# A change to a kernel

A Trainium2 kernel in raw Bass. Each change is traced through the code before it is run; then its result is given, and at the end why.

## The inputs

From the reference program:

~~~python
kernel_name = 'mk_dlrm_tower_d1_rec_r8_5b49fd'
~~~

The reference program's inputs, by name, type and shape:

~~~text
dense_ctx: float32 [512, 16]
ids: int32 [512, 32]
tbl_0: float32 [12500, 64]
tbl_1: float32 [125000, 64]
tbl_2: float32 [1000, 64]
tbl_3: float32 [12500, 64]
tbl_4: float32 [125000, 64]
tbl_5: float32 [1250, 64]
tbl_6: float32 [12500, 64]
tbl_7: float32 [1250, 64]
tbl_8: float32 [12500, 64]
tbl_9: float32 [125000, 64]
tbl_10: float32 [1250, 64]
tbl_11: float32 [1000, 64]
tbl_12: float32 [1000, 64]
tbl_13: float32 [1000, 64]
tbl_14: float32 [12500, 64]
tbl_15: float32 [1000, 64]
tbl_16: float32 [1250, 64]
tbl_17: float32 [1250, 64]
tbl_18: float32 [12500, 64]
tbl_19: float32 [1250, 64]
tbl_20: float32 [12500, 64]
tbl_21: float32 [1000, 64]
tbl_22: float32 [1250, 64]
tbl_23: float32 [1250, 64]
tbl_24: float32 [12500, 64]
tbl_25: float32 [1000, 64]
tbl_26: float32 [1000, 64]
tbl_27: float32 [1000, 64]
tbl_28: float32 [1250, 64]
tbl_29: float32 [1000, 64]
tbl_30: float32 [1000, 64]
tbl_31: float32 [1000, 64]
W_top1: float32 [272, 512]
b_top1: float32 [512]
W_top2: float32 [512, 256]
b_top2: float32 [256]
W_top3: float32 [256, 1]
L0_rec_W0: float32 [128, 1024]
L0_rec_b0: float32 [128]
L0_rec_W1: float32 [128, 2048]
L0_rec_b1: float32 [128]
L0_rec_W2: float32 [128, 2048]
L0_rec_b2: float32 [128]
~~~

## The kernel

This version passes the check below.

~~~python
from contextlib import ExitStack
import concourse.bass as bass
from concourse import mybir
FP32 = mybir.dt.float32
INT32 = mybir.dt.int32
ALU = mybir.AluOpType
ACT = mybir.ActivationFunctionType
B, NF, K = 512, 32, 64
C = 64
P = 128
Q = 32
DENSE = 16
BANK = 512
GROUPS = B // P
TILES = 8
SMP = 2 * TILES
STEPS = B // SMP
PAIRS = STEPS // 2
QUARTERS = 4
FQ = NF // QUARTERS
HF = NF // 2
D_COLS, L_COLS = 160, 128
X_AT = D_COLS + L_COLS
HALF = X_AT + HF
PROD = X_AT
BLOCKS = PROD // Q
ROW = 40
SHIFT = (0, 12, 24, 16)
SLOTS = 2 * D_COLS
A_COLS = L_COLS + HF
NS = NF + 1
W_SEQUENCE = ("w1d",) * 4 + ("x0",) + ("w0t",) * 3 + ("w1h",) * 2 + ("x1",) + ("w0z",) * 4 + ("v",) + ("x2",) \
    + ("d",) + ("w2c",) * 4 + ("x3",)
W_BANKS = sum(w[0] != "x" for w in W_SEQUENCE)
NTH = [W_SEQUENCE[:k].count(w) for k, w in enumerate(W_SEQUENCE)]
NSMALL = 9
NLATE = 3
T_BY_ACT, T_BY_DVE = (0, 2, 4, 6, 7), (1, 3, 5)
NA, ND = len(T_BY_ACT), len(T_BY_DVE)
LOOKUP_PAIRS = (GROUPS - 1) * QUARTERS // 2
HALF_B = B // 2
def dlrm_tower(nc, dense_ctx, ids, tables, W_top1, b_top1, W_top2, b_top2, W_top3,
               W0, b0, W1, b1, W2, b2, y_out):
    ctx = ExitStack()
    with ctx:
        def sb(name, shape, dt=FP32):
            return ctx.enter_context(nc.sbuf_tensor(name, shape, dt))
        def ps(name, shape):
            return ctx.enter_context(nc.psum_tensor(name, shape, FP32))
        def sem(name):
            return ctx.enter_context(nc.semaphore(name))
        X_flat = sb("X", [P, B // 2 * NF])
        X_fields = X_flat[:, :].rearrange("p (t f) -> p t f", f=NF)
        X_halves = X_flat[:, :].rearrange("p (u f) -> p u f", f=HF)
        G1_all = X_flat[:, :].rearrange("p (n y s) -> p n y s", n=STEPS, s=SMP)
        prod = sb("prod", [P, 2 * SMP * HALF])
        by_tile = [prod[:, :].rearrange("p (e t v c) -> p e t v c", e=2, v=2, c=HALF)[:, e] for e in range(2)]
        by_half = [p.rearrange("p t v c -> p (t v) c") for p in by_tile]
        fields = sb("fields", [P, 2, TILES, NS])
        PT = sb("PT", [P, SMP * PROD])
        PT_blocks = PT[:, :].rearrange("p (t b r) -> p t b r", t=TILES, r=Q)
        T_flat = sb("T_sb", [P, SLOTS * SMP])
        T_slots = T_flat[:, :].rearrange("p (c s) -> p c s", s=SMP)
        G2_flat = sb("G2_sb", [P, HF * B])
        G2_sb = G2_flat[:, :].rearrange("p (y b) -> p y b", y=HF)
        G2_parts = sb("G2_parts", [P, 2, HF * SMP])
        E_q = sb("E_q", [P, FQ, K])
        H_sb = sb("H_sb", [P, 2 * BANK])
        H_T = sb("H_T", [P, TILES, C])
        W1d = sb("W1d", [P, NF, C])
        W1h = sb("W1h", [P, HF, C])
        W2c = sb("W2c", [P, HF, P])
        W0T = sb("W0T", [P, 2 * BLOCKS, C])
        W0z = sb("W0z", [P, NF, C])
        V_T = sb("V_T", [P, 4, P])
        kept = sb("kept", [P, STEPS, NS * 4])
        b1_all = sb("b1_all", [P, C])
        ident = sb("ident", [P, P])
        ids_0 = sb("ids_0", [P, NF], INT32)
        ids_g = sb("ids_g", [P, NF], INT32)
        Wt3 = sb("Wt3", [P, 2])
        dT = sb("dT", [DENSE, B])
        b0_col = sb("b0_col", [P, 1])
        zb = sb("zb", [P, 3])
        zb64 = sb("zb64", [P, 3])
        bt1 = sb("bt1", [P, 4])
        bt2 = sb("bt2", [P, 2])
        E_0 = G2_flat[:, 0:NF * K].rearrange("p (z k) -> p z k", z=NF)
        W1_raw = G2_flat[:, 2048:4096].rearrange("p (i z) -> p i z", z=NF)
        W2_raw = G2_flat[:, 4096:6144].rearrange("p (i z) -> p i z", z=NF)
        W0_raw = G2_flat[:, 6144:7168].rearrange("p (i z) -> p i z", z=NF)
        W2_b1 = T_flat[:, 0:2048].rearrange("p (i z) -> p i z", z=NF)
        W0_sym = T_flat[0:C, 2048:2048 + 2 * PROD]
        d_raw = T_flat[:, 2624:2624 + GROUPS * DENSE].rearrange("p (g d) -> p g d", g=GROUPS)
        V_raw = T_flat[:, 2752:2752 + NF]
        Wt1 = prod[:, 0:1024].rearrange("p (a n) -> p a n", a=2)
        Wt2 = prod[:, 1024:2048].rearrange("p (a n) -> p a n", a=4)
        Wt1d = prod[0:DENSE, 2048:2560]
        zA = T_flat[:, 0:512]
        zB = T_flat[:, 512:1024]
        h1 = T_flat[:, 1024:3072].rearrange("p (m b) -> p m b", m=4)
        h2 = T_flat[:, 3072:4096].rearrange("p (m b) -> p m b", m=2)
        y_sb = T_flat[0:1, 4096:4608]
        psT = ps("psT", [P, 4, BANK])
        psX = ps("psX", [P, 4, BANK])
        small_in, late_in = sem("small_in"), sem("late_in")
        b1_in = sem("b1_in")
        w0_in, w1_in, w2_in, d_in = sem("w0_in"), sem("w1_in"), sem("w2_in"), sem("d_in")
        zeroed = sem("zeroed")
        v_products, v_raw = sem("v_products"), sem("v_raw")
        ids0_in, idsg_in = sem("ids0_in"), sem("idsg_in")
        identity = sem("identity")
        w0_sym = sem("w0_sym")
        zb_ready = sem("zb_ready")
        w_tr, w_evac = sem("w_tr"), sem("w_evac")
        first_rows = [sem(f"first_rows{q}") for q in range(QUARTERS)]
        rows_in = sem("rows_in")
        lookups_begun = sem("lookups_begun")
        x_tr = sem("x_tr")
        x_evac = [sem(f"x_evac{k}") for k in range(2)]
        px_ready, pt_ready = sem("px_ready"), sem("pt_ready")
        h_ready, h_evac, h_tr, ht_ready = sem("h_ready"), sem("h_evac"), sem("h_tr"), sem("ht_ready")
        t_ready, t_free = sem("t_ready"), sem("t_free")
        t_by_act, t_by_dve, t_stored = sem("t_by_act"), sem("t_by_dve"), sem("t_stored")
        g0_ready, g0_evac = sem("g0_ready"), sem("g0_evac")
        g1_sent = sem("g1_sent")
        turns = sem("turns")
        g2_ready, g2_copied, g2_added = sem("g2_ready"), sem("g2_copied"), sem("g2_added")
        z0_ready, z1_ready, z2_ready = sem("z0_ready"), sem("z1_ready"), sem("z2_ready")
        za_evac, zb_evac = sem("za_evac"), sem("zb_evac")
        h1_ready, h1_evac = sem("h1_ready"), sem("h1_evac")
        h2_ready, h2_evac = sem("h2_ready"), sem("h2_evac")
        y_ready, y_evac, y_sent = sem("y_ready"), sem("y_evac"), sem("y_sent")
        block = ctx.enter_context(nc.Block())
        def x_copy(copy, odd, bank, first_tile, first_field):
            rows = psX[C * odd:C * odd + C, bank, :].rearrange("p (a h s) -> p h s a", h=2, s=C)
            to = X_fields[:, bass.ds(first_tile, C), bass.ds(first_field + odd, FQ // 2, step=2)]
            for h in range(2):
                last = copy(to[C * h:C * h + C], rows[:, h])
            last.then_inc(x_evac[odd], 1)
        T_BANKS = [psT[:, 2:4], psX[:, 0:2], psX[:, 2:4], psT[:, 0:2], psT[:, 2:4], psX[:, 0:2], psT[:, 0:2], psT[:, 2:4]]
        def t_copy(copy, t):
            return copy(T_slots[:, :, 2 * t:2 * t + 2], T_BANKS[t][:, :, 0:SLOTS].rearrange("p h c -> p c h"))
        @block.sync
        def _(sp):
            sp.dma_start(ids_0[:, :], ids[0:P, :]).then_inc(ids0_in, 16)
            sp.dma_start(W1_raw.rearrange("p i z -> p (i z)"), W1).then_inc(w1_in, 16)
            sp.dma_start(W0_raw.rearrange("p i z -> p (i z)"), W0).then_inc(w0_in, 16)
            sp.dma_start(W2_raw.rearrange("p i z -> p (i z)"), W2).then_inc(w2_in, 16)
            sp.dma_start(d_raw, dense_ctx.rearrange("(g p) d -> p g d", p=P)).then_inc(d_in, 16)
            sp.dma_start(b1_all[:, :], b1[0:C].unsqueeze(0).broadcast_to([P, C])).then_inc(b1_in, 16)
            sp.dma_start(b0_col[0:C, :], b0[0:C].unsqueeze(1)).then_inc(small_in, 16)
            for r in (slice(0, C), slice(C, P)):
                sp.dma_start(zb[r, 0:1], b0[C:P].unsqueeze(1)).then_inc(small_in, 16)
                sp.dma_start(zb[r, 1:2], b1[C:P].unsqueeze(1)).then_inc(small_in, 16)
            sp.dma_start(zb[:, 2:3], b2.unsqueeze(1)).then_inc(small_in, 16)
            sp.dma_start(Wt3[:, :], W_top3.rearrange("(a p) o -> p (a o)", p=P),
                         allow_slow_non_contiguous=True).then_inc(small_in, 16)
            sp.dma_start(bt1[:, :], b_top1.rearrange("(m p) -> p m", p=P),
                         allow_slow_non_contiguous=True).then_inc(small_in, 16)
            sp.dma_start(bt2[:, :], b_top2.rearrange("(m p) -> p m", p=P),
                         allow_slow_non_contiguous=True).then_inc(small_in, 16)
            sp.sem_inc(t_free, 1)
            def keep_g1(n):
                sp.wait_ge(t_stored, n + 1)
                for v in range(2):
                    first = SMP * (D_COLS * v + L_COLS)
                    sp.dma_start(X_flat[C * v:C * v + C, bass.ds(n * (HF * SMP), HF * SMP)],
                                 T_flat[0:C, first:first + HF * SMP]).then_inc(g1_sent, 16)
                sp.wait_ge(g1_sent, 32 * (n + 1))
                sp.sem_inc(t_free, 1)
            with sp.Fori(0, STEPS - 1) as n:
                keep_g1(n)
            sp.dma_start(Wt1, W_top1[0:2 * P, :].rearrange("(a p) n -> p a n", p=P)).then_inc(late_in, 16)
            sp.dma_start(Wt1d, W_top1[2 * P:2 * P + DENSE, :]).then_inc(late_in, 16)
            sp.dma_start(Wt2, W_top2.rearrange("(a p) n -> p a n", p=P)).then_inc(late_in, 16)
            keep_g1(STEPS - 1)
            sp.wait_ge(y_evac, 1)
            sp.dma_start(y_out.rearrange("b o -> o b"), y_sb).then_inc(y_sent, 16)
            sp.wait_ge(y_sent, 16)
        @block.gpsimd
        def _(pool):
            nc.gpsimd.memset(ident[:, :], 0.0).then_inc(identity, 1)
            pool.wait_ge(identity, 1)
            nc.gpsimd.affine_select(out=ident[:, :], in_=ident[:, :], compare_op=ALU.not_equal, fill=1.0,
                                    base=0, pattern=[[-1, P]], channel_multiplier=1).then_inc(identity, 1)
            pool.wait_ge(ids0_in, 16)
            for z in range(NF):
                nc.gpsimd.indirect_dma_start(
                    out=E_0[:, z, :], out_offset=None, in_=tables[z],
                    in_offset=bass.IndirectOffsetOnAxis(ap=ids_0[:, z:z + 1], axis=0),
                ).then_inc(first_rows[z // FQ], 16)
            def lookups(g, q):
                if q == 0:
                    pool.wait_ge(x_tr, QUARTERS * g)
                    pool.sem_inc(lookups_begun, 1)
                    pool.dma_start(ids_g[:, :], ids[bass.ds(g * P, P), :]).then_inc(idsg_in, 16)
                    pool.wait_ge(idsg_in, 16 * g)
                else:
                    pool.wait_ge(x_tr, QUARTERS * g + q)
                pool.sem_inc(lookups_begun, 1)
                for z in range(FQ * q, FQ * q + FQ):
                    nc.gpsimd.indirect_dma_start(
                        out=E_q[:, z - FQ * q, :], out_offset=None, in_=tables[z],
                        in_offset=bass.IndirectOffsetOnAxis(ap=ids_g[:, z:z + 1], axis=0),
                    ).then_inc(rows_in, 16)
            with pool.Fori(1, GROUPS) as g:
                for q in range(QUARTERS):
                    lookups(g, q)
        @block.tensor
        def _(pe):
            mm = nc.tensor.matmul
            def transposed_to(out, rows, first, eye):
                n = rows.shape[1]
                return mm(out[first:first + n], rows, eye, start=True, stop=True, tile_position=(0, first))
            def x_transposes(rows, bank):
                for a in range(FQ // 2):
                    last = nc.tensor.transpose(psX[:, bank, P * a:P * a + P],
                                               rows[:, 2 * a:2 * a + 2, :].rearrange("s f k -> s (f k)"),
                                               ident[:, :])
                last.then_inc(x_tr, 1)
            def weight_bank(what, k, bank):
                if what == "w1d":
                    for zz in range(8):
                        for part in range(2):
                            last = transposed_to(bank[:, C * zz:C * zz + C], W1_raw[:, 0:C, 8 * k + zz], C * part,
                                                 ident[:, 0:C])
                if what == "w1h":
                    for zz in range(8):
                        for part in range(2):
                            last = transposed_to(bank[:, C * zz:C * zz + C], W1_raw[:, 0:C, HF * part + 8 * k + zz],
                                                 C * part, ident[:, C:P])
                if what == "w0t":
                    for b in range(8 * k, min(8 * k + 8, 2 * BLOCKS)):
                        for q in range(4):
                            last = transposed_to(bank[:, C * (b % 8):C * (b % 8) + C],
                                                 W0_sym[:, Q * b:Q * b + Q], Q * q, ident[0:C, 0:C])
                if what == "w0z":
                    for yy in range(8):
                        for j in range(4):
                            last = transposed_to(bank[:, C * yy:C * yy + C], W0_raw[:, :, 8 * k + yy], Q * j,
                                                 ident[:, C:P])
                if what == "v":
                    for j in range(4):
                        last = transposed_to(bank[:, 0:P], V_raw, Q * j, ident[:, :])
                if what == "d":
                    for g in range(GROUPS):
                        last = nc.tensor.transpose(bank[0:DENSE, P * g:P * g + P], d_raw[:, g, :], ident[:, :])
                if what == "w2c":
                    for a in range(4):
                        for part in range(2):
                            last = transposed_to(bank[:, P * a:P * a + P], W2_raw[:, 0:C, HF * part + 4 * k + a],
                                                 C * part, ident[:, :])
                last.then_inc(w_tr, 1)
            pe.wait_ge(identity, 2)
            banks = 0
            for place, what in enumerate(W_SEQUENCE):
                if what[0] == "x":
                    q = int(what[1])
                    pe.wait_ge(first_rows[q], 16 * FQ)
                    x_transposes(E_0[:, FQ * q:FQ * q + FQ, :], q)
                    continue
                if banks >= 4:
                    pe.wait_ge(w_evac, banks - 3)
                needs, value = {"w1d": (w1_in, 16), "w1h": (w1_in, 16), "w0t": (w0_sym, 1), "w0z": (w0_in, 16),
                                "v": (v_raw, 1), "d": (d_in, 16), "w2c": (w2_in, 16)}[what]
                pe.wait_ge(needs, value)
                weight_bank(what, NTH[place], psT[:, banks % 4, :])
                banks += 1
            def h_matmuls(m):
                pe.wait_ge(pt_ready, m + 1)
                pe.sem_inc(turns, 1)
                for blk in range(BLOCKS):
                    for q in range(4):
                        r = slice(Q * q, Q * q + Q)
                        for v in range(2):
                            last = mm(psX[C * v:C * v + C, q, 0:TILES * Q], W0T[r, BLOCKS * v + blk, :],
                                      PT_blocks[r, :, BLOCKS * v + blk, :],
                                      start=(blk == 0), stop=(blk == BLOCKS - 1), tile_position=(Q * q, C * v))
                last.then_inc(h_ready, 1)
            def h_transposes(m):
                pe.wait_ge(h_evac, m + 1)
                for t in range(TILES):
                    at = P * (t % 4)
                    last = nc.tensor.transpose(psX[:, t // 4, at:at + P], H_sb[:, P * t:P * t + P], ident[:, :])
                last.then_inc(h_tr, 1)
            def g0_matmuls(m, e):
                for t in range(TILES):
                    for h in range(2):
                        x = fields[C * h:C * h + C, e, t, :]
                        j, q = t % 4, t // 4
                        last = mm(psX[Q * j:Q * j + Q, 2 + h, NS * q:NS * (q + 1)], x[:, 0:NF], x,
                                  start=True, stop=True, tile_position=(C * h, Q * j))
                last.then_inc(g0_ready, 1)
            def t_matmuls(n, e):
                for t in range(TILES):
                    if t == 2:
                        pe.wait_ge(g0_evac, n + 1)
                    if t == 3:
                        pe.wait_ge(g2_copied, n + 1)
                    if t == 4:
                        pe.wait_ge(t_by_act, NA * n + 1)
                    if t in (5, 6):
                        pe.wait_ge(t_by_dve, ND * n + t - 4)
                    if t == 7:
                        pe.wait_ge(t_by_act, NA * n + 3)
                    pe.sem_inc(turns, 1)
                    for h in range(2):
                        r = slice(C * h, C * h + C)
                        weights = H_T[r, t, :]
                        out = T_BANKS[t][:, h, 0:SLOTS]
                        mm(out[0:C].rearrange("p (v c) -> p v c", v=2)[:, :, 0:A_COLS], weights,
                           by_tile[e][r, t, :, D_COLS:D_COLS + A_COLS], start=True, stop=True,
                           tile_position=(C * h, 0))
                        last = mm(out[C:P], weights, by_tile[e][r, t, :, 0:D_COLS], start=True, stop=True,
                                  tile_position=(C * h, C))
                    last.then_inc(t_ready, 1)
            def g2_matmuls(n, first, last_k):
                if first == 0:
                    pe.wait_ge(t_by_act, NA * (n + 1))
                    pe.wait_ge(t_by_dve, ND * (n + 1))
                    pe.sem_inc(t_stored, 1)
                low, high = slice(0, C), slice(C, P)
                cross = T_slots[low, :, :].rearrange("p (v c) s -> p v c s", v=2)[:, :, 0:L_COLS, :]
                for k in range(first, last_k):
                    start, stop = k == 0, k == HF - 1
                    mm(psT[low, 0, 0:HF * SMP], W1d[low, HF + k, :],
                       cross.rearrange("p v (z y) s -> p v z y s", y=HF)[:, :, :, k, :],
                       start=start, stop=stop, tile_position=(0, 0))
                    row = D_COLS * (k // 8) + HF * (k % 8)
                    mm(psT[high, 0, 0:HF * SMP], W1d[low, k, :], T_flat[low, SMP * row:SMP * (row + HF)],
                       start=start, stop=stop, tile_position=(0, C))
                    a, i = k // 4, k % 4
                    for v in range(2):
                        out = psT[C * v:C * v + C, 1, 0:HF * SMP]
                        row = D_COLS * v + ROW * i + SHIFT[a]
                        last = mm(out[:, SMP * 4 * a:], W1d[high, HF * v + k, :],
                                  T_flat[high, SMP * (row + 4 * a):SMP * (row + HF)],
                                  start=start, stop=stop and not a, tile_position=(C, C * v), skip_group_check=True)
                    if a:
                        for v in range(2):
                            out = psT[C * v:C * v + C, 1, 0:HF * SMP]
                            at = D_COLS * v + k
                            rows = T_flat[high, SMP * D_COLS * v:SMP * D_COLS * (v + 1)]\
                                .rearrange("p (i w s) -> p i w s", i=4, s=SMP)
                            if a == 1:
                                moving = rows[:, :, k, :]
                            else:
                                moving = rows[:, :, k:k + SHIFT[1] * (a - 1) + 1:SHIFT[1], :]\
                                    .rearrange("p i b s -> p b i s")
                            last = mm(out[:, 0:SMP * 4 * a], W1d[high, HF * v + k, :], moving,
                                      start=False, stop=stop, tile_position=(C, C * v), skip_group_check=True)
                if last_k == HF:
                    last.then_inc(g2_ready, 1)
            def tower_in_turn(n):
                turn = pe.snap(n % 2)
                with pe.If(turn < 1):
                    g0_matmuls(n, 0)
                    t_matmuls(n, 0)
                with pe.Else():
                    g0_matmuls(n, 1)
                    t_matmuls(n, 1)
            def step(n, lookups):
                pe.wait_ge(t_by_dve, ND * (n + 1))
                h_matmuls(n + 1)
                g2_matmuls(n, 0, 4)
                h_transposes(n + 1)
                if lookups:
                    pe.wait_ge(rows_in, 16 * FQ * (n + 1))
                    x_transposes(E_q, 3)
                g2_matmuls(n, 4, HF)
                if lookups:
                    for evac in x_evac:
                        pe.wait_ge(evac, QUARTERS + n + 1)
                pe.wait_ge(px_ready, n + 2)
                pe.wait_ge(ht_ready, n + 2)
                tower_in_turn(n + 1)
            pe.wait_ge(w_evac, W_BANKS)
            for evac in x_evac:
                pe.wait_ge(evac, QUARTERS)
            h_matmuls(0)
            h_transposes(0)
            pe.wait_ge(px_ready, 1)
            pe.wait_ge(ht_ready, 1)
            g0_matmuls(0, 0)
            t_matmuls(0, 0)
            with pe.Fori(0, 2 * LOOKUP_PAIRS) as n:
                step(n, True)
            with pe.Fori(2 * LOOKUP_PAIRS, STEPS - 1) as n:
                step(n, False)
            pe.wait_ge(t_by_dve, ND * STEPS)
            pe.wait_ge(g2_added, 2 + STEPS // 2)
            def z2(half):
                bank = psX[:, half, 0:HALF_B]
                for y in range(HF):
                    mm(bank, W2c[:, y, :], G2_sb[:, y, HALF_B * half:HALF_B * (half + 1)], start=(y == 0), stop=False)
                n0 = STEPS // 2 * half
                for j in range(4):
                    last = mm(bank.rearrange("p (n q j h) -> p n q j h", q=2, j=4, h=2)[:, :, :, j, :],
                              V_T[:, j, :],
                              kept[:, n0:n0 + STEPS // 2, 4 * NF:4 * NS].rearrange("p n (q h) -> p n q h", h=2),
                              start=False, stop=(j == 3))
                last.then_inc(z2_ready, 1)
            z2(0)
            g2_matmuls(STEPS - 1, 0, HF)
            pe.wait_ge(g1_sent, 32 * STEPS)
            for y in range(HF):
                for half in range(2):
                    n0 = STEPS // 2 * half
                    last = mm(psX[C * half:C * half + C, 2, 0:HALF_B].rearrange("p (n s) -> p n s", s=SMP),
                              W1h[:, y, :], G1_all[:, n0:n0 + STEPS // 2, y, :],
                              start=(y == 0), stop=(y == HF - 1), tile_position=(0, C * half))
            last.then_inc(z1_ready, 1)
            pe.wait_ge(g2_copied, STEPS + 1)
            for y in range(NF):
                c = 4 * y
                for j in range(4):
                    r = slice(Q * j, Q * j + Q)
                    for half in range(2):
                        n0 = STEPS // 2 * half
                        last = mm(psT[C * half:C * half + C, j, 0:C].rearrange("p (n c) -> p n c", c=4),
                                  W0z[r, y, :], kept[r, n0:n0 + STEPS // 2, c:c + 4],
                                  start=(y == 0), stop=(y == NF - 1), tile_position=(Q * j, C * half))
            last.then_inc(z0_ready, 1)
            pe.wait_ge(g2_added, 2 + STEPS)
            z2(1)
            pe.wait_ge(late_in, 16 * NLATE)
            pe.wait_ge(za_evac, 4)
            for m in range(4):
                cols = slice(P * m, P * m + P)
                mm(psT[:, m, :], Wt1[:, 0, cols], zA, start=True, stop=False)
                mm(psT[:, m, :], Wt1d[:, cols], dT[:, :], start=False, stop=False)
            pe.wait_ge(zb_evac, 2)
            for m in range(4):
                cols = slice(P * m, P * m + P)
                mm(psT[:, m, :], Wt1[:, 1, cols], zB, start=False, stop=True).then_inc(h1_ready, 1)
            for a in range(4):
                pe.wait_ge(h1_evac, a + 1)
                for m in range(2):
                    last = mm(psX[:, m, :], Wt2[:, a, P * m:P * m + P], h1[:, a, :],
                              start=(a == 0), stop=(a == 3))
                    if a == 3:
                        last.then_inc(h2_ready, 1)
            for a in range(2):
                pe.wait_ge(h2_evac, a + 1)
                last = mm(psX[0:1, 2, :], Wt3[:, a:a + 1], h2[:, a, :], start=(a == 0), stop=(a == 1))
            last.then_inc(y_ready, 1)
        @block.scalar
        def _(act):
            copy = nc.scalar.copy
            def weight_copy(what, k, bank):
                if what == "w1d":
                    last = copy(W1d[:, 8 * k:8 * k + 8, :], bank.rearrange("p (z o) -> p z o", o=C))
                if what == "w1h":
                    last = copy(W1h[:, 8 * k:8 * k + 8, :], bank.rearrange("p (z o) -> p z o", o=C))
                if what == "w0t":
                    n = min(8, 2 * BLOCKS - 8 * k)
                    last = copy(W0T[:, 8 * k:8 * k + n, :], bank[:, 0:C * n].rearrange("p (z o) -> p z o", o=C))
                if what == "w0z":
                    last = copy(W0z[:, 8 * k:8 * k + 8, :], bank.rearrange("p (z o) -> p z o", o=C))
                if what == "v":
                    act.wait_ge(zeroed, 1)
                    for j in range(4):
                        r = slice(Q * j, Q * j + Q)
                        last = copy(V_T[r, j, :], bank[r, 0:P])
                if what == "d":
                    for g in range(GROUPS):
                        cols = slice(P * g, P * g + P)
                        last = copy(dT[:, cols].rearrange("d (n t h) -> d h n t", h=2, t=TILES),
                                    bank[0:DENSE, cols].rearrange("d (h n t) -> d h n t", h=2, t=TILES))
                if what == "w2c":
                    last = copy(W2c[:, 4 * k:4 * k + 4, :], bank.rearrange("p (y o) -> p y o", o=P))
                last.then_inc(w_evac, 1)
            banks = 0
            for place, what in enumerate(W_SEQUENCE):
                if what[0] == "x":
                    q = int(what[1])
                    act.wait_ge(x_tr, q + 1)
                    x_copy(copy, 1, q, 0, FQ * q)
                    continue
                act.wait_ge(w_tr, banks + 1)
                weight_copy(what, NTH[place], psT[:, banks % 4, :])
                banks += 1
            act.wait_ge(small_in, 16 * NSMALL)
            act.sem_inc(g2_copied, 1)
            def h_copy(m):
                act.wait_ge(h_ready, m + 1)
                nc.scalar.activation(H_sb[:, :].rearrange("p (t q r) -> p q t r", t=TILES, r=Q),
                                     psX[:, :, 0:TILES * Q].rearrange("p q (t r) -> p q t r", r=Q), ACT.Identity,
                                     bias=b0_col[:, :]).then_inc(h_evac, 1)
            def g0_copy(m):
                act.wait_ge(g0_ready, m + 1)
                copy(kept[:, bass.ds(m, 1), :].rearrange("p n (c q h) -> p (n h) q c", q=2, h=2),
                     psX[:, 2:4, 0:2 * NS].rearrange("p h (q c) -> p h q c", q=2)).then_inc(g0_evac, 1)
            def t_copies(n):
                act.wait_ge(t_free, n + 1)
                for t in T_BY_ACT:
                    act.wait_ge(t_ready, TILES * n + t + 1)
                    t_copy(copy, t).then_inc(t_by_act, 1)
            def g2_copy(n):
                act.wait_ge(g2_ready, n + 1)
                act.wait_ge(g2_added, n + 2)
                copy(G2_parts[:, :, :], psT[:, 0:2, 0:HF * SMP]).then_inc(g2_copied, 1)
            def step(n, lookups):
                h_copy(n + 1)
                if lookups:
                    first_tile = act.snap((n // QUARTERS) * C + C)
                    first_field = act.snap((n % QUARTERS) * FQ)
                    act.wait_ge(x_tr, QUARTERS + n + 1)
                    for odd in range(2):
                        x_copy(copy, odd, 3, first_tile, first_field)
                g2_copy(n)
                g0_copy(n + 1)
                t_copies(n + 1)
            h_copy(0)
            g0_copy(0)
            t_copies(0)
            with act.Fori(0, 2 * LOOKUP_PAIRS) as n:
                step(n, True)
            with act.Fori(2 * LOOKUP_PAIRS, STEPS - 1) as n:
                step(n, False)
            act.wait_ge(zb_ready, 1)
            act.wait_ge(z2_ready, 1)
            act.wait_ge(g2_ready, STEPS)
            act.wait_ge(g1_sent, 32 * STEPS)
            g2_copy(STEPS - 1)
            def zb_copy(half):
                nc.scalar.activation(zB[:, HALF_B * half:HALF_B * (half + 1)], psX[:, half, 0:HALF_B], ACT.Identity,
                                     bias=zb64[:, 2:3]).then_inc(zb_evac, 1)
            zb_copy(0)
            act.wait_ge(z1_ready, 1)
            for half in range(2):
                r = slice(C * half, C * half + C)
                nc.scalar.activation(zA[C:P, HALF_B * half:HALF_B * (half + 1)], psX[r, 2, 0:HALF_B], ACT.Identity,
                                     bias=zb64[r, 1:2]).then_inc(za_evac, 1)
            act.wait_ge(z0_ready, 1)
            for half in range(2):
                r = slice(C * half, C * half + C)
                nc.scalar.activation(zA[0:C, HALF_B * half:HALF_B * (half + 1)]
                                     .rearrange("p (u j h) -> p j u h", j=4, h=2),
                                     psT[r, :, 0:C].rearrange("p j (u h) -> p j u h", h=2),
                                     ACT.Identity, bias=zb64[r, 0:1]).then_inc(za_evac, 1)
            act.wait_ge(z2_ready, 2)
            zb_copy(1)
            for m in range(4):
                act.wait_ge(h1_ready, m + 1)
                nc.scalar.activation(h1[:, m, :], psT[:, m, :], ACT.Relu, bias=bt1[:, m:m + 1]).then_inc(h1_evac, 1)
            for m in range(2):
                act.wait_ge(h2_ready, m + 1)
                nc.scalar.activation(h2[:, m, :], psX[:, m, :], ACT.Relu, bias=bt2[:, m:m + 1]).then_inc(h2_evac, 1)
            act.wait_ge(y_ready, 1)
            for g in range(GROUPS):
                cols = slice(P * g, P * g + P)
                last = copy(y_sb[:, cols].rearrange("o (h n t) -> o n t h", h=2, t=TILES),
                            psX[0:1, 2, cols].rearrange("o (n t h) -> o n t h", h=2, t=TILES))
            last.then_inc(y_evac, 1)
        @block.vector
        def _(dve):
            tt = nc.vector.tensor_tensor
            cp = nc.vector.tensor_copy
            nc.vector.memset(b0_col[C:P, :], 0.0)
            nc.vector.memset(V_T[:, :, :], 0.0).then_inc(zeroed, 1)
            nc.vector.memset(fields[:, :, :, NF:NS], 1.0)
            dve.wait_ge(w0_in, 16)
            w0 = W0_raw[0:C, :, :]
            def sym(out, z0, nz, y0, ny):
                return tt(out, w0[:, z0:z0 + nz, y0:y0 + ny],
                          w0[:, y0:y0 + ny, z0:z0 + nz].rearrange("p y z -> p z y"), ALU.add)
            for v in range(2):
                squares = W0_sym[:, PROD * v:PROD * v + D_COLS].rearrange("p (i w) -> p i w", w=ROW)
                for a in range(4):
                    z0 = HF * v + 4 * a
                    at = SHIFT[a] + 4 * a
                    cp(squares[:, :, at:at + 4], w0[:, z0:z0 + 4, z0:z0 + 4])
                    if a < 3:
                        sym(squares[:, :, at + 4:SHIFT[a] + HF], z0, 4, z0 + 4, HF - 4 * a - 4)
                last = sym(W0_sym[:, PROD * v + D_COLS:PROD * (v + 1)].rearrange("p (z y) -> p z y", y=HF),
                           8 * v, 8, HF, HF)
            last.then_inc(w0_sym, 1)
            dve.wait_ge(w2_in, 16)
            dve.wait_ge(b1_in, 16)
            tt(W2_b1, W2_raw, b1_all[:, :].unsqueeze(2).broadcast_to([P, C, NF]), ALU.mult).then_inc(v_products, 1)
            dve.wait_ge(v_products, 1)
            nc.vector.tensor_reduce(V_raw, W2_b1.rearrange("p i z -> p z i"), mybir.AxisListType.X, ALU.add)\
                .then_inc(v_raw, 1)
            dve.wait_ge(small_in, 16 * NSMALL)
            nc.vector.tensor_scalar_mul(zb64[:, :], zb[:, :], float(K)).then_inc(zb_ready, 1)
            def times(out, x, z0, nz, y0, ny):
                shape = [P, x.shape[1], nz, ny]
                return tt(out, x[:, :, z0:z0 + nz].unsqueeze(3).broadcast_to(shape),
                          x[:, :, y0:y0 + ny].unsqueeze(2).broadcast_to(shape), ALU.mult)
            def cross(e, first_tile, v, y0, ny):
                x = X_fields[:, bass.ds(first_tile, TILES), :]
                out = by_tile[e][:, :, v, D_COLS:X_AT].rearrange("p t (z y) -> p t z y", y=HF)
                return times(out[:, :, :, y0:y0 + ny], x, 8 * v, 8, HF + y0, ny)
            def square(e, a, x, out, y0, ny):
                rows = out.rearrange("p u (i w) -> p u i w", w=ROW)
                return times(rows[:, :, :, SHIFT[a] + y0:SHIFT[a] + y0 + ny], x, 4 * a, 4, y0, ny)
            def x_of(e, first_tile):
                cp(fields[:, e, :, 0:NF], X_fields[:, bass.ds(first_tile, TILES), :])
                return cp(by_half[e][:, :, X_AT:HALF], X_halves[:, bass.ds(2 * first_tile, SMP), :])
            def products(e, first_tile):
                x = X_halves[:, bass.ds(2 * first_tile, SMP), :]
                for a in range(4):
                    square(e, a, x, by_half[e][:, :, 0:D_COLS], 4 * a, HF - 4 * a)
                for v in range(2):
                    cross(e, first_tile, v, 0, HF)
                x_of(e, first_tile).then_inc(px_ready, 1)
            def ht_sum(m):
                dve.wait_ge(h_tr, m + 1)
                nc.vector.tensor_reduce(H_T[:, :, :], psX[:, 0:2, :].rearrange("p b (t v o) -> p (b t) o v", v=2, o=C),
                                        mybir.AxisListType.X, ALU.add).then_inc(ht_ready, 1)
            def t_copies(n):
                dve.wait_ge(t_free, n + 1)
                for t in T_BY_DVE:
                    dve.wait_ge(t_ready, TILES * n + t + 1)
                    t_copy(cp, t).then_inc(t_by_dve, 1)
            def transposes(e):
                return nc.vector.transpose(PT[:, :].rearrange("p (u c) -> p u c", c=PROD),
                                           by_half[e][:, :, 0:PROD])
            for q in range(QUARTERS):
                dve.wait_ge(x_tr, q + 1)
                x_copy(cp, 0, q, 0, FQ * q)
                for evac in x_evac:
                    dve.wait_ge(evac, q + 1)
                v = q // 2
                x = X_fields[:, 0:TILES, HF * v:HF * v + HF]
                out = by_tile[0][:, :, v, 0:D_COLS]
                for a in range(4):
                    y0, y1 = max(4 * a, 8 * (q % 2)), 8 * (q % 2) + 8
                    if y0 < y1:
                        square(0, a, x, out, y0, y1 - y0)
                if v:
                    for u in range(2):
                        cross(0, 0, u, 8 * (q % 2), 8)
            x_of(0, 0).then_inc(px_ready, 1)
            dve.wait_ge(px_ready, 1)
            transposes(0).then_inc(pt_ready, 1)
            dve.sem_inc(g2_added, 2)
            products(1, TILES)
            ht_sum(0)
            dve.wait_ge(px_ready, 2)
            dve.wait_ge(h_ready, 1)
            transposes(1).then_inc(pt_ready, 1)
            def add(n):
                dve.wait_ge(g2_copied, n + 2)
                part = G2_parts[:, :, :].rearrange("p k (y s) -> p k y s", s=SMP)
                tt(G2_sb[:, :, bass.ds(n * SMP, SMP)], part[:, 0], part[:, 1], ALU.add).then_inc(g2_added, 1)
            def step(n, e, quarters):
                t_copies(n)
                if quarters is not None:
                    for evac in x_evac:
                        dve.wait_ge(evac, quarters)
                dve.wait_ge(t_ready, TILES * (n + 1))
                products(e, dve.snap((n + 2) * TILES))
                ht_sum(n + 1)
                dve.wait_ge(px_ready, n + 3)
                dve.wait_ge(h_ready, n + 2)
                transposes(e).then_inc(pt_ready, 1)
                add(n)
            with dve.Fori(0, LOOKUP_PAIRS) as r:
                for e in range(2):
                    step(2 * r + e, e, dve.snap(((r + 1) // QUARTERS) * QUARTERS + QUARTERS))
            for evac in x_evac:
                dve.wait_ge(evac, QUARTERS * GROUPS)
            with dve.Fori(LOOKUP_PAIRS, PAIRS - 1) as r:
                for e in range(2):
                    step(2 * r + e, e, None)
            t_copies(STEPS - 2)
            ht_sum(STEPS - 1)
            add(STEPS - 2)
            t_copies(STEPS - 1)
            add(STEPS - 1)
_TABLES = [f"tbl_{f}" for f in range(NF)]
_INS = ["dense_ctx", "ids", *_TABLES, "W_top1", "b_top1", "W_top2", "b_top2", "W_top3",
        "L0_rec_W0", "L0_rec_b0", "L0_rec_W1", "L0_rec_b1", "L0_rec_W2", "L0_rec_b2"]
def kernel(**inputs):
    import numpy as _np
    import concourse.bacc as _bacc
    from concourse import mybir as _mybir
    from concourse.bass_utils import run_bass_kernel_spmd as _run
    nc = _bacc.Bacc("TRN2", target_bir_lowering=False, num_devices=1)
    arrays, aps = {}, {}
    for name in _INS:
        a = _np.ascontiguousarray(inputs[name])
        arrays[f"in_{name}"] = a
        aps[name] = nc.dram_tensor(f"in_{name}", a.shape, _mybir.dt.from_np(a.dtype), kind="ExternalInput").ap()
    y = nc.dram_tensor("y", [B, 1], _mybir.dt.float32, kind="ExternalOutput").ap()
    dlrm_tower(nc, aps["dense_ctx"], aps["ids"], [aps[t] for t in _TABLES],
               aps["W_top1"], aps["b_top1"], aps["W_top2"], aps["b_top2"], aps["W_top3"],
               aps["L0_rec_W0"], aps["L0_rec_b0"], aps["L0_rec_W1"], aps["L0_rec_b1"],
               aps["L0_rec_W2"], aps["L0_rec_b2"], y)
    r = _run(nc, [arrays], core_ids=[0])
    return r.results[0]["y"]
~~~

## The check

Each version is built for the chip and then run in the instruction-level simulator with its race detector on. The run must end, and the outputs must be finite and agree with the reference within bounds. A version can fail by a data race, a semaphore race, a deadlock, NaN or inf, wrong values, a read of memory that it has not written, or a refusal by the build. The simulator fills memory that was never written with NaN and refuses most reads of bytes that still belong to an earlier tile.

## Change 1, to the kernel above

~~~diff
--- before.py
+++ after.py
@@ -34,6 +34,7 @@
 W_BANKS = sum(w[0] != "x" for w in W_SEQUENCE)
 NTH = [W_SEQUENCE[:k].count(w) for k, w in enumerate(W_SEQUENCE)]
 NSMALL = 9
+ARRIVAL = (2, 3, 0, 1)
 NLATE = 3
 T_BY_ACT, T_BY_DVE = (0, 2, 4, 6, 7), (1, 3, 5)
 NA, ND = len(T_BY_ACT), len(T_BY_DVE)
@@ -119,6 +120,7 @@
         x_tr = sem("x_tr")
         x_evac = [sem(f"x_evac{k}") for k in range(2)]
         px_ready, pt_ready = sem("px_ready"), sem("pt_ready")
+        first_products, pt_first = sem("first_products"), sem("pt_first")
         h_ready, h_evac, h_tr, ht_ready = sem("h_ready"), sem("h_evac"), sem("h_tr"), sem("ht_ready")
         t_ready, t_free = sem("t_ready"), sem("t_free")
         t_by_act, t_by_dve, t_stored = sem("t_by_act"), sem("t_by_dve"), sem("t_stored")
@@ -132,8 +134,9 @@
         h2_ready, h2_evac = sem("h2_ready"), sem("h2_evac")
         y_ready, y_evac, y_sent = sem("y_ready"), sem("y_evac"), sem("y_sent")
         block = ctx.enter_context(nc.Block())
+        FIRST_X = [psX[:, 2, :], psX[:, 3, :], psX[:, 0, :], psT[:, 0, :]]
         def x_copy(copy, odd, bank, first_tile, first_field):
-            rows = psX[C * odd:C * odd + C, bank, :].rearrange("p (a h s) -> p h s a", h=2, s=C)
+            rows = bank[C * odd:C * odd + C].rearrange("p (a h s) -> p h s a", h=2, s=C)
             to = X_fields[:, bass.ds(first_tile, C), bass.ds(first_field + odd, FQ // 2, step=2)]
             for h in range(2):
                 last = copy(to[C * h:C * h + C], rows[:, h])
@@ -185,11 +188,12 @@
             nc.gpsimd.affine_select(out=ident[:, :], in_=ident[:, :], compare_op=ALU.not_equal, fill=1.0,
                                     base=0, pattern=[[-1, P]], channel_multiplier=1).then_inc(identity, 1)
             pool.wait_ge(ids0_in, 16)
-            for z in range(NF):
-                nc.gpsimd.indirect_dma_start(
-                    out=E_0[:, z, :], out_offset=None, in_=tables[z],
-                    in_offset=bass.IndirectOffsetOnAxis(ap=ids_0[:, z:z + 1], axis=0),
-                ).then_inc(first_rows[z // FQ], 16)
+            for q in ARRIVAL:
+                for z in range(FQ * q, FQ * q + FQ):
+                    nc.gpsimd.indirect_dma_start(
+                        out=E_0[:, z, :], out_offset=None, in_=tables[z],
+                        in_offset=bass.IndirectOffsetOnAxis(ap=ids_0[:, z:z + 1], axis=0),
+                    ).then_inc(first_rows[q], 16)
             def lookups(g, q):
                 if q == 0:
                     pool.wait_ge(x_tr, QUARTERS * g)
@@ -215,7 +219,7 @@
                 return mm(out[first:first + n], rows, eye, start=True, stop=True, tile_position=(0, first))
             def x_transposes(rows, bank):
                 for a in range(FQ // 2):
-                    last = nc.tensor.transpose(psX[:, bank, P * a:P * a + P],
+                    last = nc.tensor.transpose(bank[:, P * a:P * a + P],
                                                rows[:, 2 * a:2 * a + 2, :].rearrange("s f k -> s (f k)"),
                                                ident[:, :])
                 last.then_inc(x_tr, 1)
@@ -252,13 +256,37 @@
                             last = transposed_to(bank[:, P * a:P * a + P], W2_raw[:, 0:C, HF * part + 4 * k + a],
                                                  C * part, ident[:, :])
                 last.then_inc(w_tr, 1)
+            def h_part(blk, v, start, stop):
+                for q in range(4):
+                    r = slice(Q * q, Q * q + Q)
+                    last = mm(psX[C * v:C * v + C, q, 0:TILES * Q], W0T[r, BLOCKS * v + blk, :],
+                              PT_blocks[r, :, BLOCKS * v + blk, :],
+                              start=start, stop=stop, tile_position=(Q * q, C * v))
+                return last
+            def h_first(early):
+                if early:
+                    for evac in x_evac:
+                        pe.wait_ge(evac, 3)
+                pe.wait_ge(pt_first, 2 if early else 4)
+                squares, crosses = range(D_COLS // Q), range(D_COLS // Q, BLOCKS)
+                low, high = (crosses, squares) if early else (squares, crosses)
+                for i in range(len(squares)):
+                    for v, blocks in enumerate((low, high)):
+                        if i < len(blocks):
+                            last = h_part(blocks[i], v, early and i == 0, not early and i == len(blocks) - 1)
+                if not early:
+                    last.then_inc(h_ready, 1)
             pe.wait_ge(identity, 2)
             banks = 0
             for place, what in enumerate(W_SEQUENCE):
                 if what[0] == "x":
-                    q = int(what[1])
+                    i = int(what[1])
+                    q = ARRIVAL[i]
+                    if i == 3:
+                        pe.wait_ge(w_evac, W_BANKS)
+                        h_first(True)
                     pe.wait_ge(first_rows[q], 16 * FQ)
-                    x_transposes(E_0[:, FQ * q:FQ * q + FQ, :], q)
+                    x_transposes(E_0[:, FQ * q:FQ * q + FQ, :], FIRST_X[i])
                     continue
                 if banks >= 4:
                     pe.wait_ge(w_evac, banks - 3)
@@ -367,7 +395,7 @@
                 h_transposes(n + 1)
                 if lookups:
                     pe.wait_ge(rows_in, 16 * FQ * (n + 1))
-                    x_transposes(E_q, 3)
+                    x_transposes(E_q, psX[:, 3, :])
                 g2_matmuls(n, 4, HF)
                 if lookups:
                     for evac in x_evac:
@@ -375,10 +403,9 @@
                 pe.wait_ge(px_ready, n + 2)
                 pe.wait_ge(ht_ready, n + 2)
                 tower_in_turn(n + 1)
-            pe.wait_ge(w_evac, W_BANKS)
             for evac in x_evac:
                 pe.wait_ge(evac, QUARTERS)
-            h_matmuls(0)
+            h_first(False)
             h_transposes(0)
             pe.wait_ge(px_ready, 1)
             pe.wait_ge(ht_ready, 1)
@@ -474,9 +501,9 @@
             banks = 0
             for place, what in enumerate(W_SEQUENCE):
                 if what[0] == "x":
-                    q = int(what[1])
-                    act.wait_ge(x_tr, q + 1)
-                    x_copy(copy, 1, q, 0, FQ * q)
+                    i = int(what[1])
+                    act.wait_ge(x_tr, i + 1)
+                    x_copy(copy, 1, FIRST_X[i], 0, FQ * ARRIVAL[i])
                     continue
                 act.wait_ge(w_tr, banks + 1)
                 weight_copy(what, NTH[place], psT[:, banks % 4, :])
@@ -508,7 +535,7 @@
                     first_field = act.snap((n % QUARTERS) * FQ)
                     act.wait_ge(x_tr, QUARTERS + n + 1)
                     for odd in range(2):
-                        x_copy(copy, odd, 3, first_tile, first_field)
+                        x_copy(copy, odd, psX[:, 3, :], first_tile, first_field)
                 g2_copy(n)
                 g0_copy(n + 1)
                 t_copies(n + 1)
@@ -618,30 +645,43 @@
             def transposes(e):
                 return nc.vector.transpose(PT[:, :].rearrange("p (u c) -> p u c", c=PROD),
                                            by_half[e][:, :, 0:PROD])
-            for q in range(QUARTERS):
-                dve.wait_ge(x_tr, q + 1)
-                x_copy(cp, 0, q, 0, FQ * q)
+            def first_transposes(v, first, last):
+                return nc.vector.transpose(PT[:, :].rearrange("p (t v c) -> p t v c", v=2, c=PROD)[:, :, v, first:last],
+                                           by_tile[0][:, :, v, first:last])
+            for i, q in enumerate(ARRIVAL):
+                dve.wait_ge(x_tr, i + 1)
+                x_copy(cp, 0, FIRST_X[i], 0, FQ * q)
                 for evac in x_evac:
-                    dve.wait_ge(evac, q + 1)
-                v = q // 2
+                    dve.wait_ge(evac, i + 1)
+                v, odd = q // 2, q % 2
                 x = X_fields[:, 0:TILES, HF * v:HF * v + HF]
                 out = by_tile[0][:, :, v, 0:D_COLS]
                 for a in range(4):
-                    y0, y1 = max(4 * a, 8 * (q % 2)), 8 * (q % 2) + 8
+                    y0, y1 = max(4 * a, 8 * odd), 8 * odd + 8
                     if y0 < y1:
-                        square(0, a, x, out, y0, y1 - y0)
-                if v:
-                    for u in range(2):
-                        cross(0, 0, u, 8 * (q % 2), 8)
+                        last = square(0, a, x, out, y0, y1 - y0)
+                if v == 0:
+                    last = cross(0, 0, odd, 0, HF)
+                last.then_inc(first_products, 1)
+                dve.wait_ge(first_products, i + 1)
+                if odd:
+                    first_transposes(v, 0, D_COLS).then_inc(pt_first, 1)
+                if v == 0:
+                    first_transposes(odd, D_COLS, PROD).then_inc(pt_first, 1)
             x_of(0, 0).then_inc(px_ready, 1)
-            dve.wait_ge(px_ready, 1)
-            transposes(0).then_inc(pt_ready, 1)
+            dve.sem_inc(pt_ready, 1)
             dve.sem_inc(g2_added, 2)
             products(1, TILES)
-            ht_sum(0)
             dve.wait_ge(px_ready, 2)
             dve.wait_ge(h_ready, 1)
-            transposes(1).then_inc(pt_ready, 1)
+            for first in (0, TILES // 2):
+                if first:
+                    ht_sum(0)
+                tiles = slice(first, first + TILES // 2)
+                last = nc.vector.transpose(
+                    PT[:, :].rearrange("p (t v c) -> p t v c", v=2, c=PROD)[:, tiles],
+                    by_tile[1][:, tiles, :, 0:PROD])
+            last.then_inc(pt_ready, 1)
             def add(n):
                 dve.wait_ge(g2_copied, n + 2)
                 part = G2_parts[:, :, :].rearrange("p k (y s) -> p k y s", s=SMP)
~~~

### Trace

1. Hunks in order.
 - `ARRIVAL = (2, 3, 0, 1)`: order of the field quarters of group 0.
 - Semaphores `first_products` and `pt_first` are added.
 - `FIRST_X`: psX banks 2, 3, 0 and psT bank 0. `x_copy` takes a bank AP.
 - Pool: gathers into `E_0` are issued in `ARRIVAL` order, with `first_rows[q]`.
 - PE: `x_transposes` takes an AP. `h_part` and `h_first` split `h_matmuls(0)` in two. The early half stands before x3, and the `w_evac` wait moves there.
 - ACT: x copies use `FIRST_X` and `ARRIVAL`.
 - DVE: group-0 products are reordered, `PT` is transposed in four parts, `pt_ready` gets a bare increment, and the tile-1 transpose is halved around `ht_sum(0)`.

2. Gathers. For q=2, z=16..23, eight increments of 16 reach `first_rows[2]`. PE waits `first_rows[q], 16 * FQ` = 128 on the same q and reads `E_0[:, 16:24, :]`. Each quarter has its own semaphore, so no other quarter can fill the count. Pool then waits `x_tr` ≥ 4, which needs all four transposes, whatever their order.

3. Bank reuse. The weight banks in sequence are w1d 0-3, w0t 4-6, w1h 7-8, w0z 9-12, v 13, d 14, w2c 15-18, which makes 19 = `W_BANKS`. x0, x1, x2 go to psX banks 2, 3, 0, each unused before. x3 goes to psT bank 0, last used by bank number 16 (w2c). Could ACT still be reading it? `pe.wait_ge(w_evac, W_BANKS)` stands before x3, and ACT's 19 weight copies all precede its x3 copy. Neither overlap nor a cycle results.

4. x_copy. `bank[C * odd:C * odd + C]` is [64, 512], the shape the old index gave. DVE takes partitions 0-63 and ACT 64-127 of one bank. The Trainium skill (PSUM page) puts collisions at bank × quadrant, and these are different quadrants. Destination field is `FQ * ARRIVAL[i]` on ACT and `FQ * q` on DVE, which is equal: 16, 24, 0, 8. Each engine's copy of i waits for `x_tr` ≥ i+1.

5. DVE loop by hand.
 - i=0, q=2, v=1, odd=0: squares a=0 over y 0..7 and a=1 over y 4..7; a=2 has y0=8=y1 and is skipped. Inputs are fields 16..23, which are present. `first_products`=1, no transpose.
 - i=1, q=3, odd=1: a=0,1,2 over 8..15 and a=3 over 12..15. Fields 16..31 are present. After `first_products` ≥ 2, squares of v=1 are transposed and `pt_first`=1.
 - i=2, q=0, v=0, odd=0: two squares, then `cross(0, 0, 0, 0, HF)`, which reads z 0..7 and fields 16..31, all present. Crosses of v=0 are transposed and `pt_first`=2.
 - i=3, q=1: the remaining squares of v=0 and `cross` with z 8..15. Then squares of v=0 (`pt_first`=3) and crosses of v=1 (`pt_first`=4).
 All four sections of `prod` tile 0 are formed once and transposed once. Square rows fill all 40 columns: 0-15, 16-27, 32-39, 28-31.

6. Does each transpose see its operands? A same-engine read needs a wait, and `dve.wait_ge(first_products, i + 1)` stands between. The increment is on the last product; the PSUM page calls the VectorE queue strict FIFO, and the i=0 squares read at i=1 lie behind the same count. `last` is always set, since a=0 always has a nonempty range. `X_fields` reads follow both `x_evac` waits at i+1.

7. Transpose geometry. The section bounds 0, 160, 288 are multiples of 32, so the 32×32 blocks do not straddle. `PT` as `(t v c)` with 8·2·288 = 4608 matches `(t b r)` with b = 9v+blk. The half-tile form is [P, 4, 2, 288] on both sides: three free dims, within the ISA's 4-D tensor layout that the SBUF page names. The builder's own dimension check for this instruction is not printed; the operands of the DVE products here already have three free dims.

8. `h_first(True)`. It waits `x_evac` ≥ 3 on both, so banks 2, 3, 0 are read out before all four psX banks are written, and `pt_first` ≥ 2. `low` = crosses 5..8 for v=0, `high` = squares 0..4 for v=1. These are exactly the two sections transposed at counts 1 and 2. `W0T` is covered by `w_evac` 19.
 Could this deadlock? DVE reaches `pt_first`=2 after `x_tr` ≥ 3, already issued, and ACT's third x copy. DVE's earlier v and W0 work needs only DMAs. No cycle.

9. Accumulation. Start is set at i==0 for each v and q: bank q, partitions 0-63 or 64-127. The skill's zero region is bank × written quadrants, so v=0 and v=1 do not clear each other. Between the halves only x3 is written, in psT bank 0, so the psX bits stay. Late: `low` = squares 0..4 stops at i=4; `high` = crosses 5..8 stops at i=3. All nine blocks per v are summed once, with start once and stop once. The last instruction issued is v=0, q=3 at i=4. It carries `h_ready`, and matmuls complete in program order by the TensorE page.

10. `PT` traffic. The early half reads `PT_blocks` b = 5..8 and 9..13; DVE at i=3 writes b = 0..4 and 14..17. The bytes are disjoint, though interleaved per tile. Would a bounding-range view object? ACT and DVE already write alternate fields of `X_fields` together in the passing code, so element ranges are what counts. The odd fields 9..15 that ACT writes and the fields 0..7 and 16..31 that DVE reads are also disjoint.

11. Removed waits. `px_ready` ≥ 1 on DVE only guarded the whole transpose of tile 0; its sources are now under `first_products`, and the X columns are not transposed. PE still waits `px_ready` ≥ 1 before g0, behind `x_of(0, 0)` and the products. The moved `w_evac` wait was closed in step 3.

12. `dve.sem_inc(pt_ready, 1)` is a sequencer act and can fire before the transposes end. Who waits at 1? `h_matmuls(0)` is gone; the first waiter is `h_matmuls(1)` at 2, which needs the increment on the second half transpose. Both increments come from DVE in queue order. Steady-state step n gives n+3, as before.

13. Halved transpose. `h_ready` ≥ 1 precedes both halves, so the PE reads of `PT` for m=0 are done. `px_ready` ≥ 2 covers `products(1, TILES)`. Between them `ht_sum(0)` waits `h_tr` ≥ 1, fed by PE after ACT's `h_evac`, neither of which needs `pt_ready` 2. It reads psX banks 0-1; T_BANKS[1] overwrites them only after `ht_ready` ≥ 1. g0 writes only banks 2-3, already copied by ACT. No loop of waits.

14. Aliases. `b0_col[C:P]` is memset by DVE and read by ACT in `h_copy(0)`: the order runs memset, `pt_first`, PE, `h_ready`. T_flat copies follow `t_ready`, after all weight transposes. psT bank 0 next receives T tile 3, after PE's `x_evac` ≥ 4.

15. Weighing. No fault was found. The riskiest new access is PE's early read of partly built `PT` with open psX groups; `pe.wait_ge(pt_first, 2 if early else 4)` closes it, along with `x_evac` ≥ 3. The small remainder is the builder's view of the four-dimensional transpose operand. The forecast is a pass.

Verdict before the run: it passes the check (chance of passing: 92 in 100).

### Result

The version passed the check. It also gave the right result on a Trainium2 chip.

## Why change 1 passed

A near version read memory that it had not written, or went out of bounds:

~~~text
RuntimeError: Attempt to read data for psum tensor psX (id: 2) accessed memory that's partially uninitialized
~~~

From that version to this one:

~~~diff
--- before.py
+++ after.py
@@ -135,5 +135,5 @@
         y_ready, y_evac, y_sent = sem("y_ready"), sem("y_evac"), sem("y_sent")
         block = ctx.enter_context(nc.Block())
-        FIRST_X = [psX[:, 0, :], psX[:, 1, :], psX[:, 2, :], psT[:, 0, :]]
+        FIRST_X = [psX[:, 2, :], psX[:, 3, :], psX[:, 0, :], psT[:, 0, :]]
         def x_copy(copy, odd, bank, first_tile, first_field):
             rows = bank[C * odd:C * odd + C].rearrange("p (a h s) -> p h s a", h=2, s=C)
~~~

The place easiest to break is the full PSUM read in `t_copy`. It reads columns `0:SLOTS`, 0 to 319, of both banks. Into partitions 0-63, `t_matmuls` writes only `[:, :, 0:A_COLS]`, 144 of each 160 columns. Columns 144-159 and 304-319 are left to earlier writers.

For `T_BANKS[2]`, psX banks 2 and 3, the H matmuls write only `0:TILES * Q`, columns 0-255, and the g0 matmuls only columns 0-65. Before tile 2's copy, columns 304-319 of partitions 0-63 there come only from the first x transposes, which fill all 512 columns. `FIRST_X = [psX[:, 2, :], psX[:, 3, :], psX[:, 0, :], psT[:, 0, :]]` sends two of them to banks 2 and 3. Bank 1 needs none, since `h_transposes` fills banks 0 and 1; the weight banks fill psT.

The near version used psX banks 0, 1, 2, so bank 3, partitions 0-63, columns 304-319 had no writer. Its message, "partially uninitialized" on psX, fits; the reader is likely ACT's tile-2 `t_copy`. The passing kernel before the change was protected by `x_transposes(..., q)`, which filled all four banks.

The rule comes from the check and the message. The printed consumers do not use those low-partition columns: the g2 rows end at 288 and the g1 rows at 144 and 304.

The trace in hindsight. The forecast was right, but no step decided the deepest risk. Steps 3, 4, 8 and 9 close bank reuse, quadrants, early `PT` reads and open groups soundly. None compares the columns `t_copy` reads with those `t_matmuls` writes, so the need to fill banks 2 and 3 is missed, and step 15 names a different riskiest access. The result settles step 7's doubt about the builder and the transpose operand, and step 10's about interleaved `PT` ranges in the race detector. The chip run gave the right result as well.

To carry over. When a change moves the first full-bank PSUM writes to other banks, check every later read that is wider than its own matmuls' output and find who wrote the gap columns of each bank.
